# A change to a kernel

A Trainium2 kernel in raw Bass. Each change is traced through the code before it is run; then its result is given, and at the end why.

## The inputs

From the reference program:

~~~python
kernel_name = 'mk_conv_seq_d4_conv_nchw256_r4_f172ab'
~~~

The reference program's inputs, by name, type and shape:

~~~text
x: float32 [8, 64, 16, 16]
L0_conv_Wq: float32 [8, 64]
L0_conv_bq: float32 [8]
L0_conv_Wk: float32 [8, 64]
L0_conv_bk: float32 [8]
L0_conv_Wv: float32 [32, 64]
L0_conv_bv: float32 [32]
L0_conv_Wo: float32 [64, 32]
L0_conv_bo: float32 [64]
L0_conv_gamma: float32 [1]
L1_conv_Wq: float32 [8, 64]
L1_conv_bq: float32 [8]
L1_conv_Wk: float32 [8, 64]
L1_conv_bk: float32 [8]
L1_conv_Wv: float32 [64, 64]
L1_conv_bv: float32 [64]
L2_conv_gamma0: float32 [64]
L2_conv_beta0: float32 [64]
L2_conv_w0: float32 [64, 64, 3, 3]
L2_conv_gamma1: float32 [64]
L2_conv_beta1: float32 [64]
L2_conv_w1: float32 [64, 64, 3, 3]
L3_conv_weight: float32 [4, 4, 16]
L3_conv_bias: float32 [4, 16]
~~~

## The kernel

This version passes the check below. Parts that the changes do not touch are left out, as marked.

~~~python
from contextlib import ExitStack
import concourse.bass as bass
import numpy as np
from concourse import mybir
F32 = mybir.dt.float32
F16 = mybir.dt.float16
BF16 = mybir.dt.bfloat16
U32 = mybir.dt.uint32
ALU = mybir.AluOpType
ACT = mybir.ActivationFunctionType
AX = mybir.AxisListType
P = 128
B, C, H, W = 8, 64, 16, 16
G = 2
PAIRS = B // G
N = H * W
CH = N // P
FREE = PAIRS * N
LAYERS = 2
ITERS = LAYERS * PAIRS
CQ = C // 8
CV = C // 2
PARTS = ((0, 0), (0, 1), (1, 0), (1, 1), (0, 2), (2, 0), (1, 2), (2, 1))
SPLIT = 3
BLOCK = 32
PART_ROWS = (0, 64, 96)
TAPS = 9
HALF = 512
Q = 4
CJ = C // Q
NTOT = B * N
BN_EPS = 1e-5
M2 = 2
WARM = (4, 6, 2, 4, 1, 13)
LEAD = 5
WARM_START = (6, 3, 4)
E_MIN = 3.2e-19
# ... lines 38 to 41 left out
P_COLS = P_W3 + Q * Q
K_ID = 0
K_M2 = K_ID + P
K_FIRST = K_M2 + 1
K_AVG = K_FIRST
K_DIF = K_AVG + P
K_REP = K_DIF + P
K_ONES = K_REP + P
K_MASKJ = K_ONES + P
K_HOT = K_MASKJ + C
K_EXPO = K_HOT + Q
K_EPSN = K_EXPO + Q
K_OWN = K_EPSN + Q * Q
K_COLS = K_OWN + G * P
A_P0, A_V0, A_O0, A_P1, A_V1 = (P * n for n in range(5))
A_COLS = 5 * P
def constants():
# ... lines 59 to 62 left out
    k[:, K_ID:K_ID + P] = np.eye(P)
    k[:, K_AVG:K_AVG + P] = 0.5 * same_c
    k[:, K_DIF:K_DIF + P] = np.where(same_c, np.where(same_g, 0.5, -0.5), 0)
    k[:, K_REP:K_REP + P] = (part[:, None] % CJ == part[None, :] % CJ) / NTOT
    k[:, K_ONES:K_ONES + P] = 1.0 / (P * C * TAPS)
    k[:, K_MASKJ:K_MASKJ + C] = part[:, None] % CJ == part[None, :C] % CJ
    k[:, K_HOT:K_HOT + Q] = (part[:, None] % C) // CJ == np.arange(Q)
    k[:, K_EXPO] = -0.5
    k[:, K_EXPO + 1:K_EXPO + Q] = -0.5 * k[:, K_HOT + 1:K_HOT + Q]
    k[:, K_EPSN:K_EPSN + Q * Q] = (BN_EPS * NTOT / G * k[:, K_HOT:K_HOT + Q, None]
                                   * np.eye(Q)).reshape(P, Q * Q)
    k[:, K_M2] = -2.0
    for g in range(G):
        k[:, K_OWN + g * P:K_OWN + (g + 1) * P] = same_c * (part[:, None] // C == g)
    return k
def selectors():
    out = np.zeros((P, 3, P), np.float16)
    out[:, 0] = np.eye(P)
    for g in range(G):
        for n, pair in enumerate(PARTS):
            for o in range(2):
                for ch in range(CQ):
                    row = PART_ROWS[pair[o]] + (o * G + g) * CQ + ch
                    out[row, 1 + o, g * C + n * CQ + ch] = 1.0
    return out
def build(nc, x, attn_w, params, consts, select, conv_w, out):
    with ExitStack() as ctx:
        def sb(name, shape, dt=F32):
            return ctx.enter_context(nc.sbuf_tensor(name, shape, dt))
        def sem(name):
            return ctx.enter_context(nc.semaphore(name))
        xs = [sb(f"x{n}", [P, FREE]) for n in range(LAYERS + 1)]
        aw = sb("aw", [P, A_COLS])
        prm = sb("prm", [P, P_COLS])
        kst = sb("kst", [P, K_COLS])
        half = sb("half", [P, 3, P], F16)
        cw = [sb(f"cw{n}", [P, TAPS, C]) for n in range(2)]
        wv0 = sb("wv0", [P, P])
        const0 = sb("const0", [P, 1])
        gbo = sb("gbo", [P, 1])
        cut = sb("cut", [P, ITERS, N])
        qk = sb("qk", [P, ITERS, 2, N], BF16)
        vt = sb("vt", [P, 2, CH, P])
        negmax = sb("negmax", [P, 2, G * CH])
        total = sb("total", [P, 2, G * CH])
        lntot = sb("lntot", [P, 2, G * CH])
        shift = sb("shift", [P, 2, CH, P])
        shift_t = sb("shift_t", [P, 2, N], BF16)
        ones16 = sb("ones16", [P, P], BF16)
        probs = sb("probs", [P, 2, G, CH, N])
        stats = [sb(f"stats{n}", [P, 6 * k]) for n, k in ((0, PAIRS), (1, PAIRS))]
        mv = [sb(f"mv{n}", [P, 2]) for n in range(2)]
        npre = sb("npre", [P, 1])
        act_sum = sb("act_sum", [P, 1])
        tap_all = sb("tap_all", [P, C])
        nxm = sb("nxm", [P, 1])
        nscale = sb("nscale", [P, 1])
        rstd = [sb(f"rstd{n}", [P, 1]) for n in range(2)]
        bn_s = [sb(f"bn_s{n}", [P, 1]) for n in range(2)]
        bn_b = [sb(f"bn_b{n}", [P, 1]) for n in range(2)]
        gb_max, gb_room, pow2, ipow2 = (sb(name, [P, 2]) for name in ("gb_max", "gb_room", "pow2", "ipow2"))
        gb = sb("gb", [P, 2, 2])
        sign = [sb(f"sign{n}", [P, TAPS, C]) for n in range(2)]
        taps = [sb(f"taps{n}", [P, TAPS, C], BF16) for n in range(2)]
        wabs = [sb(f"wabs{n}", [P, 1]) for n in range(2)]
        e_floor, einv, eps1 = (sb(name, [P, 1]) for name in ("e_floor", "einv", "eps1"))
        emean = sb("emean", [P, 2])
        zn = [sb(f"zn{n}", [P, 2, N]) for n in range(2)]
        lnvar = [sb(f"lnvar{n}", [P, 1]) for n in range(2)]
        act32 = sb("act32", [P, FREE])
        base = sb("base", [P, N])
        hi = [sb(f"hi{n}", [P, PAIRS, H, W], F16) for n in range(2)]
        lo = [sb(f"lo{n}", [P, PAIRS, H, W], F16) for n in range(2)]
        xc = sb("xc", [P, FREE])
        yc = sb("yc", [P, FREE])
        yt = sb("yt", [P, FREE // P, G, C])
        gmask = sb("gmask", [P, Q, CJ])
        cov = sb("cov", [P, Q])
        cov_q = sb("cov_q", [P, Q, Q])
        dmean = sb("dmean", [P, 1])
        sums = sb("sums", [P, PAIRS])
        sum_all = sb("sum_all", [P, 1])
        sum_q = sb("sum_q", [P, Q])
        means = sb("means", [P, Q])
        zc = sb("zc", [P, FREE])
        dd = sb("dd", [P, Q, Q])
        roots = sb("roots", [P, Q - 1])
        lnp, lnp1 = sb("lnp", [P, 1]), sb("lnp1", [P, 1])
        hot01 = [sb(f"hot01{n}", [P, Q]) for n in range(2)]
        tt = sb("tt", [P, Q, 2 * Q])
        upd = sb("upd", [P, Q, 2 * Q])
        inv = sb("inv", [P, Q - 1])
        piv = sb("piv", [P, 1])
        prod = sb("prod", [P, Q, Q])
        coef = sb("coef", [P, Q])
        final_w = sb("final_w", [P, Q, CJ])
        res = sb("res", [P, FREE])
        both = ctx.enter_context(nc.psum_tensor("both", [P, 2, HALF], F32))
        banks = [both[:, n - 2] if n in (2, 3) else
                 ctx.enter_context(nc.psum_tensor(f"bank{n}", [P, HALF], F32)) for n in range(8)]
        GROUPS = 6 * PAIRS
        pb_rep, pb_v, pb_pv = banks[0], banks[1], banks[3]
        pb_s, pb_t = [banks[n] for n in (2, 4, 5)], banks[6:8]
        pb_conv = [[banks[n] for n in ns] for ns in ((0, 1, 4, 5), (6, 7, 2, 0))]
        pb_small = banks[3]
        pb_e = banks[6]
        pb_yt = banks[4:8]
        pb_gram = banks[1]
        pb_out = [[banks[n] for n in ns] for ns in ((6, 7), (4, 5), (2, 0), (1, 3))]
        PIECES = tuple((k, first) for k in (0, 2) for first in (0, P))
        pb_warm = banks[6]
        pb_q = banks[1]
        pb_mean = banks[7]
        R_COL = 64
        pb_taps = banks[7][:, N:N + C]
        pb_pivot = banks[1][:, N:N + 1]
        pb_bias = banks[4]
        pb_means = banks[2]
        x_in = [sem(f"x_in{n}") for n in range(PAIRS)]
        p0_in, vo0_in, aw1_in = sem("p0_in"), sem("vo0_in"), sem("aw1_in")
        prm_in, id_in, half_in, kst_in = sem("prm_in"), sem("id_in"), sem("half_in"), sem("kst_in")
        cw_in = [sem(f"cw_in{n}") for n in range(2)]
        wv0_mm, wv0_set, const0_set = sem("wv0_mm"), sem("wv0_set"), sem("const0_set")
        gbo_set = sem("gbo_set")
        proj_mm, part0_out = sem("proj_mm"), sem("part0_out")
# ... lines 188 to 199 left out
        sign_out, taps_out = sem("sign_out"), sem("taps_out")
        wabs_out, e_mm = sem("wabs_out"), sem("e_mm")
        emean_out, floor_out, einv_out, eps_out = (sem("emean_out"), sem("floor_out"), sem("einv_out"),
                                                   sem("eps_out"))
# ... lines 204 to 230 left out
        def x_of(i):
            lay, b = divmod(i, PAIRS)
            return xs[lay][:, b * N:(b + 1) * N]
        def wait_x(eng, i):
            if i < PAIRS:
                eng.wait_ge(x_in[i], 16)
            else:
                eng.wait_ge(x_out, i - PAIRS + 1)
        def mixed(i):
            return pb_pv[:, 0:N] if i < ITERS - 1 else pb_rep[:, 0:N]
        def rows_of(i):
            return pb_s[(2 * i + 1) % 3][:, 0:N]
        def lanes(g):
            return slice(g * C, (g + 1) * C)
        def quarter(q):
            return slice(q * N, (q + 1) * N)
        def proj(i):
            return {1: banks[7], 3: pb_v}.get(i, pb_pv)[:, N:2 * N]
        def bias_of(i):
            return P_BQK0 if i < PAIRS else P_BQK1
        def tops(t):
            return t.bitcast(BF16)[:, 1::2]
        def shifts_of(i, part):
            return shift[:, i % 2].rearrange("p u (g c) -> p g u c", g=G)[:, :, :, part]
        def shift_tops(i, part):
            view = shift[:, i % 2].bitcast(BF16)
            return view.rearrange("p u (g c) -> p g u c", g=G)[:, :, :, 2 * part + 1]
        def kept(d, size):
            return slice(max(0, -d), size - max(0, d))
        def shifted(d, size):
            return slice(max(0, d), size + min(0, d))
        def result(n, g):
            first = n * N + g * P
            return res[:, first:first + P]
        def img(ap):
            return ap.rearrange("p (r w) -> p r w", r=H)
        @block.sync
        def _(sp):
# ... lines 269 to 276 left out
            for n in range(2):
                sp.dma_start(cw[n][:], conv_w[n].rearrange("p (t c) -> p t c", t=TAPS)).then_inc(cw_in[n], 16)
            sp.dma_start(kst[:, K_FIRST:], consts[:, K_FIRST:]).then_inc(kst_in, 16)
            for n in range(len(PIECES) - 1):
# ... lines 281 to 285 left out
        def _(pool):
            nc.gpsimd.memset(shift[:], 0.0).then_inc(shift_set, 1)
            nc.gpsimd.memset(ones16[:], 1.0).then_inc(ones16_set, 1)
            def parts1(i):
                pool.wait_ge(part0_out, i + 1)
                pool.wait_ge(part1_out, i)
                some = cut[PART_ROWS[1]:P, i]
                nc.gpsimd.tensor_tensor(some, some, tops(some), ALU.subtract).then_inc(part1_out, 1)
            def parts2(i):
                pool.wait_ge(part1_out, i + 1)
                pool.wait_ge(part2_out, i)
                some = cut[PART_ROWS[2]:P, i]
                nc.gpsimd.tensor_tensor(some, some, tops(some), ALU.subtract).then_inc(part2_out, 1)
# ... lines 299 to 350 left out
            nc.gpsimd.tensor_scalar(base[:], x_of(ITERS - 1), prm[:, P_BV1:P_BV1 + 1], 1.0,
                                    ALU.add, ALU.mult).then_inc(base_out, 1)
            pool.wait_ge(base_out, 1)
            shifts(6)
# ... lines 355 to 357 left out
            def tap_values(n):
                pool.wait_ge(sign_out, n + 1)
                pool.wait_ge(pow2_out, 1)
                nc.gpsimd.tensor_scalar(taps[n][:], sign[n][:], pow2[:, n:n + 1], 1.0,
                                        ALU.mult, ALU.mult).then_inc(taps_out, 1)
                pool.wait_ge(taps_out, n + 1)
            tap_values(0)
            tap_values(1)
            def epsilon():
# ... lines 367 to 374 left out
                nc.gpsimd.tensor_tensor(stats[1][:, M2:M2 + 1], stats[1][:, M2:M2 + 1], eps1[:],
                                        ALU.add).then_inc(eps1_set, 1)
                nc.gpsimd.tensor_scalar(nscale[:], emean[:, 1:2], -1.0 / N, 1.0, ALU.mult, ALU.mult).then_inc(pivot_set, 1)
                nc.gpsimd.tensor_scalar(nxm[:], mv[0][:, 0:1], -1.0, 1.0, ALU.mult, ALU.mult).then_inc(pivot_set, 1)
# ... lines 379 to 383 left out
                nc.gpsimd.tensor_tensor(bn_s[n][:], gb[:, n, 0:1], rstd[n][:], ALU.mult).then_inc(scale_out, 1)
                pool.wait_ge(scale_out, n + 1)
                nc.gpsimd.tensor_tensor(bn_b[n][:], mv[n][:, 0:1], bn_s[n][:], ALU.mult).then_inc(shift_part, 1)
                pool.wait_ge(shift_part, n + 1)
                nc.gpsimd.tensor_tensor(bn_b[n][:], gb[:, n, 1:2], bn_b[n][:], ALU.subtract).then_inc(shift0_set, 1)
                pool.wait_ge(shift0_set, n + 1)
                if n == 0:
                    epsilon()
            pool.wait_ge(pre_out, 1)
            for q in (1, 3):
                nc.gpsimd.tensor_scalar(xc[:, quarter(q)], xs[LAYERS][:, quarter(q)], npre[:], 1.0,
                                        ALU.add, ALU.mult).then_inc(xc_pool, 1)
            pool.wait_ge(xc_pool, 2)
            pivot = tt[:].rearrange("p i r -> p (i r)")[:, ::2 * Q + 1]
            def power(j):
                nc.gpsimd.tensor_tensor(roots[:, j:j + 1], pivot[:, j:j + 1], kst[:, K_EXPO + j:K_EXPO + j + 1],
                                        ALU.pow).then_inc(root_out, 1)
                pool.wait_ge(root_out, 1 if j == 0 else 2)
            pool.wait_ge(a_out, 1)
            power(0)
            nc.gpsimd.tensor_scalar(hot01[0][:], hot, roots[:, 0:1], 1.0, ALU.mult, ALU.mult).then_inc(hot_pool, 1)
            pool.wait_ge(hot_pool, 1)
            pool.wait_ge(pivot_out, 2)
            power(2)
        @block.scalar
        def _(act):
            act.dma_start(aw[:, A_P0:A_V0], attn_w[:, A_P0:A_V0]).then_inc(p0_in, 16)
            act.dma_start(aw[:, A_V0:A_P1], attn_w[:, A_V0:A_P1]).then_inc(vo0_in, 16)
            nc.scalar.preload_act_table_set("natural_log_exp_and_others")
            act.wait_ge(prm_in, 16)
            def first_bias():
                nc.scalar.activation(gbo[:], prm[:, P_BO:P_BO + 1], ACT.Identity,
                                     scale=prm[:, P_GAMMA:P_GAMMA + 1]).then_inc(gbo_set, 1)
            def value_weights():
                act.wait_ge(wv0_mm, 1)
                nc.scalar.activation(wv0[:], pb_e[:, 0:P], ACT.Identity,
                                     scale=prm[:, P_GAMMA:P_GAMMA + 1]).then_inc(wv0_set, 1)
            def value_bias():
                act.wait_ge(gbo_set, 1)
                nc.scalar.activation(const0[:], pb_e[:, P:P + 1], ACT.Identity, scale=prm[:, P_GAMMA:P_GAMMA + 1],
                                     bias=gbo[:]).then_inc(const0_set, 1)
            def first_values():
                act.wait_ge(v_mm, 1)
                act.wait_ge(part0_out, PAIRS)
                nc.scalar.activation(vt[:, 0], pb_v[:, 0:CH * P].rearrange("p (t c) -> p t c", t=CH),
                                     ACT.Identity).then_inc(v_out, 1)
            def totals(i, g, halves=range(CH)):
                if i >= 2:
                    act.wait_ge(shift_out, i - 1)
                act.wait_ge(max_out, 2 * i + g + 1)
                for t in halves:
                    n = g * CH + t
                    part = pb_s[(2 * i + g) % 3][:, t * N:(t + 1) * N]
                    nc.scalar.activation(part, part, ACT.Exp,
                                         bias=negmax[:, i % 2, n:n + 1],
                                         accum_out=total[:, i % 2, n:n + 1]).then_inc(total_out, 1)
            def logs(i):
                act.wait_ge(total_out, 4 * i + 4)
                nc.scalar.activation(lntot[:, i % 2, :], total[:, i % 2, :], ACT.Ln).then_inc(ln_out, 1)
            def signs(n):
                act.wait_ge(cw_in[n], 16)
                nc.scalar.activation(sign[n][:], cw[n][:], ACT.Sign).then_inc(sign_out, 1)
            def exps(i, images=range(G)):
                if i >= 2:
                    act.wait_ge(pv_mm, i - 1)
                for g in images:
                    act.wait_ge(t_mm, 2 * i + g + 1)
                    nc.scalar.activation(probs[:, i % 2, g], pb_t[g][:].rearrange("p (t n) -> p t n", t=CH),
                                         ACT.Exp).then_inc(exp_out, 1)
            def shift_rows(i):
                act.wait_ge(rows_mm, i + 1)
                if i >= 2:
                    act.wait_ge(t_mm, 2 * (i - 1))
                nc.scalar.activation(shift_t[:, i % 2, :], rows_of(i), ACT.Identity).then_inc(rows_out, 1)
            first_bias()
            value_weights()
            value_bias()
            act.wait_ge(rep_mm, 1)
            nc.scalar.activation(qk[:, 0, 1], pb_s[2][:, 0:N], ACT.Identity).then_inc(k0_out, 1)
            totals(0, 0)
            totals(0, 1)
            logs(0)
            first_values()
            totals(1, 0)
            totals(1, 1)
            logs(1)
            exps(0)
            totals(2, 0)
            totals(2, 1)
            logs(2)
            exps(1)
            totals(3, 0)
            shift_rows(2)
            totals(3, 1)
            logs(3)
            exps(2)
            shift_rows(3)
            totals(4, 0)
            totals(4, 1)
            logs(4)
            exps(3)
            shift_rows(4)
            totals(5, 0)
            totals(5, 1)
            logs(5)
            exps(4)
            totals(6, 0)
            totals(6, 1)
            logs(6)
            exps(5)
            totals(7, 0)
            totals(7, 1)
            logs(7)
            exps(6)
            exps(7)
            signs(0)
            signs(1)
            act.wait_ge(last_stats, 1)
            nc.scalar.activation(xs[LAYERS][:, quarter(PAIRS - 1)], mixed(ITERS - 1), ACT.Identity).then_inc(x_last, 1)
            act.wait_ge(x_last, 1)
            for n in range(2):
                if n == 1:
                    act.wait_ge(tap_mm, 1)
                    nc.scalar.activation(tap_all[:], pb_taps, ACT.Identity).then_inc(tap_sum_out, 1)
                act.wait_ge(var_out, n + 1)
                nc.scalar.activation(lnvar[n][:], mv[n][:, 1:2], ACT.Ln).then_inc(lnvar_out, 1)
                act.wait_ge(lnvar_out, n + 1)
                nc.scalar.activation(rstd[n][:], lnvar[n][:], ACT.Exp, scale=-0.5).then_inc(rstd_out, 1)
                act.wait_ge(rstd_out, n + 1)
                for q in range(2):
                    act.wait_ge(z_out, 2 * n + q + 1)
                    out_hi = hi[n][:, q].rearrange("p r w -> p (r w)")
                    if n == 1 and q == 1:
                        nc.scalar.activation(out_hi, zn[n][:, q], ACT.Relu, scale=rstd[n][:], bias=gb[:, n, 1:2],
                                             accum_out=act_sum[:]).then_inc(hi_act, 1)
                    else:
                        nc.scalar.activation(out_hi, zn[n][:, q], ACT.Relu, scale=rstd[n][:],
                                             bias=gb[:, n, 1:2]).then_inc(hi_act, 1)
                act.wait_ge(shift0_set, n + 1)
                for q in range(2, PAIRS):
                    if n == 1:
                        act.wait_ge(lo_out, q + 1)
                    src = xs[LAYERS][:, quarter(q)] if n == 0 else pb_conv[0][q][:, 0:N]
                    nc.scalar.activation(act32[:, quarter(q)], src, ACT.Relu, scale=bn_s[n][:],
                                         bias=bn_b[n][:]).then_inc(act_out, 1)
                if n == 0:
                    act.wait_ge(e_mm, 1)
                    nc.scalar.activation(emean[:], pb_mean[:, 0:2], ACT.Identity).then_inc(emean_out, 1)
            act.wait_ge(pivot_mm, 1)
            act.wait_ge(pivot_set, 2)
            nc.scalar.activation(npre[:], pb_pivot, ACT.Identity, scale=nscale[:],
                                 bias=nxm[:]).then_inc(pre_out, 1)
            act.wait_ge(pre_out, 1)
            for q in range(0, PAIRS, 2):
                nc.scalar.activation(xc[:, quarter(q)], xs[LAYERS][:, quarter(q)], ACT.Identity,
                                     bias=npre[:]).then_inc(xc_out, 1)
            for q in range(PAIRS - 1):
                act.wait_ge(yt_mm, q + 1)
                nc.scalar.activation(yt[:, 2 * q:2 * q + 2],
                                     pb_yt[q][:, 0:2 * P].rearrange("p (k g c) -> p k g c", k=2, g=G),
                                     ACT.Identity).then_inc(yt_out, 1)
            act.wait_ge(sum_mm, 1)
            nc.scalar.activation(dmean[:], pb_bias[:, 0:1], ACT.Identity, scale=-2.0 / NTOT).then_inc(dmean_out, 1)
            act.wait_ge(dmean_out, 1)
            for q in range(2):
                nc.scalar.activation(zc[:, quarter(q)], yc[:, quarter(q)], ACT.Identity,
                                     bias=dmean[:]).then_inc(zc_out, 1)
            act.wait_ge(pivot_out, 1)
            nc.scalar.activation(lnp1[:], tt[:, 1, 1:2], ACT.Ln).then_inc(lnp1_out, 1)
            act.wait_ge(lnp1_out, 1)
            nc.scalar.activation(roots[:, 1:2], lnp1[:], ACT.Exp,
                                 scale=kst[:, K_EXPO + 1:K_EXPO + 2]).then_inc(root1_out, 1)
            act.wait_ge(root1_out, 1)
            act.wait_ge(hot_pool, 1)
            nc.scalar.activation(hot01[1][:], hot01[0][:], ACT.Identity, scale=roots[:, 1:2]).then_inc(hot_out, 1)
            act.wait_ge(pivot_out, Q - 1)
            nc.scalar.activation(lnp[:], tt[:, Q - 1, Q - 1:Q], ACT.Ln).then_inc(lnp_out, 1)
            act.wait_ge(lnp_out, 1)
            nc.scalar.activation(piv[:], lnp[:], ACT.Exp, scale=kst[:, K_EXPO + Q - 1:K_EXPO + Q]).then_inc(piv_out, 1)
# ... lines 563 to 573 left out
        def _(pe):
            mm = nc.tensor.matmul
            ident = kst[:, K_ID:K_ID + P]
            def value_weights():
                pe.wait_ge(vo0_in, 16)
                pe.wait_ge(prm_in, 16)
                mm(pb_e[:, 0:P], aw[0:C, A_V0:A_V0 + P], aw[0:C, A_O0:A_O0 + P], start=True, stop=True)
                mm(pb_e[:, P:P + 1], aw[0:C, A_O0:A_O0 + P], prm[0:C, P_BV0:P_BV0 + 1],
                   start=True, stop=True).then_inc(wv0_mm, 1)
            one = nc.const_aps.tensor(1.0, (P, 1), BF16)
            filler, filled = one.to_broadcast([P, P]), one.to_broadcast([P, HALF])
            def keep_warm(count, bank=pb_warm):
                for _ in range(count):
                    for h in range(2):
                        mm(bank[lanes(h)], filler[:, lanes(h)], filled, start=True, stop=True)
            def project(i):
                wait_x(pe, i)
                if i in (0, PAIRS):
                    pe.wait_ge(p0_in if i == 0 else aw1_in, 16)
                if i >= 2:
                    pe.wait_ge(part0_out, i - 1 if i < PAIRS else i)
                w = A_P0 if i < PAIRS else A_P1
                for h in range(2):
                    last = mm(proj(i)[lanes(h)], aw[:, w + h * C:w + (h + 1) * C], x_of(i), start=True, stop=True)
                last.then_inc(proj_mm, 1)
            def replicate(i):
# ... lines 600 to 605 left out
                for o in range(2):
                    for h in range(2):
                        to = pb_s[2][lanes(h), 0:N] if i == 0 and o == 1 else pb_rep[lanes(h), o * N:(o + 1) * N]
                        last = mm(to, half[:, 1 + o, lanes(h)], tops(cut[:, i]),
                                  start=True, stop=True)
                last.then_inc(rep_mm, 1)
            def values(i):
# ... lines 613 to 618 left out
                for t in range(CH):
                    for h in range(2):
                        cols = t * P + h * C
                        last = mm(pb_v[lanes(h), t * P:(t + 1) * P], x_of(i)[:, cols:cols + C], wv,
                                  start=True, stop=True)
                last.then_inc(v_mm, 1)
            def scores(i):
# ... lines 626 to 634 left out
                for t in range(CH):
                    for g in range(G):
                        rows = slice(C * g, C * (g + 1))
                        last = mm(pb_s[(2 * i + g) % 3][:, t * N:(t + 1) * N], qk[rows, i, 0, t * P:(t + 1) * P],
                                  qk[rows, i, 1, :], start=True, stop=True)
                        if t == CH - 1:
                            last.then_inc(s_mm, 1)
            def scores_t(i):
                if i == 0:
                    pe.wait_ge(part0_out, 2)
                    pe.wait_ge(ones16_set, 1)
                    pe.wait_ge(const0_set, 1)
                else:
                    pe.wait_ge(exp_out, 2 * i)
                for t in range(CH):
                    for g in range(G):
                        rows = slice(C * g, C * (g + 1))
                        mm(pb_t[g][:, t * N:(t + 1) * N], qk[rows, i, 1, t * P:(t + 1) * P],
                           qk[rows, i, 0, :], start=(t == 0), stop=False, skip_group_check=True)
            def add_shifts(i):
                pe.wait_ge(rows_out, i + 1)
                for g in range(G):
                    rows = slice(C * g, C * (g + 1))
                    mm(pb_t[g][:].rearrange("p (t n) -> p t n", t=CH), ones16[rows, :],
                       shift_t[rows, i % 2, :].unsqueeze(1).to_broadcast([C, CH, N]),
                       start=False, stop=True, skip_group_check=True).then_inc(t_mm, 1)
            def shifts_to_rows(i):
                pe.wait_ge(shift_out, i + 1)
                tops = shift[:, i % 2].bitcast(BF16)
                for u in range(CH):
                    for h in range(2):
                        last = mm(rows_of(i)[lanes(h), u * P:(u + 1) * P], tops[:, u, P * h + 1:P * (h + 1):2],
                                  half[:, 0, :], start=True, stop=True)
                last.then_inc(rows_mm, 1)
            def last_shortcut():
                pe.wait_ge(base_out, 1)
                pe.wait_ge(id_in, 16)
                pe.wait_ge(qk_out, ITERS)
                for h in range(2):
                    mm(mixed(ITERS - 1)[lanes(h)], ident[:, lanes(h)], base[:], start=True, stop=False,
                       skip_group_check=True)
            def mix(i):
                pe.wait_ge(v_out, i + 1)
# ... lines 678 to 758 left out
            def combine(n, some):
                cols = slice(some.start * 6, some.stop * 6)
                for other in range(2):
                    for g in range(G):
                        h = 1 - g if other else g
                        own = K_OWN + g * P + h * C
                        last = mm(both[lanes(h), 1 - other, cols], kst[lanes(g), own:own + C],
                                  stats[n][lanes(g), cols], start=True, stop=True)
                if some.stop == PAIRS:
                    last.then_inc(comb_mm, 1)
            order = [4] + [k for k in range(TAPS) if k != 4]
            def inputs_ready(n, q, part):
                if part == 1:
                    pe.wait_ge(lo_out, n * PAIRS + q + 1)
                elif q < 2:
                    pe.wait_ge(hi_act, 2 * n + q + 1)
                else:
                    pe.wait_ge(hi_dve, 2 * n + q - 1)
            def conv_tap(n, q, part, k):
# ... lines 778 to 781 left out
                for g in range(G):
                    to = 1 - g if q % 2 else g
                    last = mm(img(pb_conv[n][q][lanes(to), 0:N])[:, kept(dy, H), kept(dx, W)],
                              taps[n][lanes(g), tap, :],
                              (hi, lo)[part][n][lanes(g), q, shifted(dy, H), shifted(dx, W)],
                              start=(part == 0 and k == 0), stop=(part == 1 and k == TAPS - 1),
                              skip_group_check=True)
                if part == 1 and k == TAPS - 1:
                    last.then_inc(conv_mm, 1)
            def conv_steps(n, steps):
                runs = [[(q, part, k) for q in range(first, PAIRS, 2) for part in range(2) for k in range(TAPS)]
                        for first in range(2)]
                for at in steps:
                    if at < len(runs[0]):
                        conv_tap(n, *runs[0][at])
                    if at >= LEAD:
                        conv_tap(n, *runs[1][at - LEAD])
            STEPS = 2 * 2 * TAPS + LEAD
            def transposed(q):
                pe.wait_ge(yc_out, q + 1)
                for k in range(2):
                    col = (2 * q + k) * P
                    last = nc.tensor.transpose(pb_yt[q][:, k * P:(k + 1) * P], yc[:, col:col + P], ident)
                last.then_inc(yt_mm, 1)
            def gram(q):
                if q == PAIRS - 1:
                    pe.wait_ge(yt_dve, 1)
                else:
                    pe.wait_ge(yt_out, q + 1)
                for k in range(2 * q, 2 * q + 2):
                    for g in range(G):
                        last = mm(pb_gram[lanes(g), 0:C], yt[:, k, g, 0:C], yt[:, k, g, :],
                                  start=(k == 0), stop=(k == FREE // P - 1), skip_group_check=True)
                if q == PAIRS - 1:
                    last.then_inc(gram_mm, 1)
# ... lines 817 to 821 left out
            combine(0, range(PAIRS - 1, PAIRS))
            pe.wait_ge(wabs_out, 2)
            for n in range(2):
                last = mm(pb_mean[:, n:n + 1], kst[:, K_ONES:K_ONES + P], wabs[n][:],
                          start=True, stop=True)
            last.then_inc(e_mm, 1)
            keep_warm(WARM[1], pb_q)
# ... lines 829 to 831 left out
            pe.wait_ge(eps1_set, 1)
            pe.wait_ge(stats_out, PAIRS - 1)
            combine(1, range(PAIRS - 1))
            pe.wait_ge(stats_out, PAIRS)
            combine(1, range(PAIRS - 1, PAIRS))
            pe.wait_ge(taps_out, 2)
            for k in range(TAPS):
                last = mm(pb_taps, half[:, 0, :], taps[1][:, k, :], start=(k == 0), stop=(k == TAPS - 1))
            last.then_inc(tap_mm, 1)
            keep_warm(WARM[3])
            pe.wait_ge(z_out, 3)
            mm(pb_small[:, R_COL:R_COL + Q * Q], kst[:, K_REP:K_REP + P], kst[:, K_EPSN:K_EPSN + Q * Q],
               start=True, stop=False, skip_group_check=True)
            pivot_at = 2 * TAPS
            conv_steps(1, range(pivot_at))
            pe.wait_ge(tap_sum_out, 1)
            pe.wait_ge(hi_act, 4)
            for g in range(G):
                last = mm(pb_pivot[lanes(g)], tap_all[lanes(0)], act_sum[lanes(0)], start=True, stop=True)
            last.then_inc(pivot_mm, 1)
            conv_steps(1, range(pivot_at, STEPS))
            for q in range(PAIRS):
                transposed(q)
            for q in range(PAIRS):
                gram(q)
            pe.wait_ge(sum_out, 1)
            mm(pb_means[:, 0:Q], kst[:, K_REP:K_REP + P], sum_q[:], start=True, stop=True).then_inc(means_mm, 1)
            mm(pb_bias[:, 0:1], kst[:, K_AVG:K_AVG + P], sum_all[:], start=True, stop=True).then_inc(sum_mm, 1)
            keep_warm(WARM[4])
            pe.wait_ge(cov_out, 1)
            mm(pb_small[:, R_COL:R_COL + Q * Q], kst[:, K_REP:K_REP + P],
               cov_q[:].rearrange("p i r -> p (i r)"), start=False, stop=True,
               skip_group_check=True).then_inc(cov_mm, 1)
            keep_warm(WARM[5])
            pe.wait_ge(fw_out, 1)
            weights = final_w[:].rearrange("p q j -> p (q j)")
            for n, (k, first) in enumerate(PIECES):
                pe.wait_ge(zc_out, k + 2)
                for g in range(G):
                    for half_out in range(2):
                        at = (k + half_out) * N + first
                        last = mm(pb_out[n][g][lanes(half_out), 0:P], weights[lanes(g)],
                                  zc[lanes(g), at:at + P], start=True, stop=True)
                    last.then_inc(fin_mm, 1)
        @block.vector
        def _(dve):
            ve = nc.vector
            steps = [0]
            def step(ins):
                ins.then_inc(dve_step, 1)
                steps[0] += 1
                dve.wait_ge(dve_step, steps[0])
            dve.wait_ge(prm_in, 16)
            def powers_of_two():
                both_gb = prm[:, P_BNG0:P_BNG0 + 4].rearrange("p (n k) -> p n k", n=2)
                step(ve.tensor_reduce(gb_max[:], both_gb, AX.X, ALU.max, apply_absolute_value=True))
                step(ve.tensor_scalar(gb_room[:], gb_max[:], 1e-30, 1.0 / FP16_ROOM, ALU.max, ALU.mult))
                step(ve.tensor_scalar(pow2[:].bitcast(U32), gb_room[:].bitcast(U32), 0x7F800000, None,
                                      ALU.bitwise_and))
                ve.reciprocal(ipow2[:], pow2[:]).then_inc(pow2_out, 1)
                dve.wait_ge(pow2_out, 1)
                step(ve.tensor_tensor(gb[:], both_gb, ipow2[:].unsqueeze(2).to_broadcast([P, 2, 2]), ALU.mult))
            def weight_sum(n):
                dve.wait_ge(cw_in[n], 16)
                ve.tensor_reduce(wabs[n][:], cw[n][:], AX.XY, ALU.add,
                                 apply_absolute_value=True).then_inc(wabs_out, 1)
            def maxima(i, g):
                if i >= 2:
                    dve.wait_ge(shift_out, i - 1)
                dve.wait_ge(s_mm, 2 * i + g + 1)
                ve.tensor_reduce(negmax[:, i % 2, g * CH:(g + 1) * CH],
                                 pb_s[(2 * i + g) % 3][:].rearrange("p (t n) -> p t n", t=CH),
                                 AX.X, ALU.max, negate=True).then_inc(max_out, 1)
            def first_parts(i):
                dve.wait_ge(proj_mm, i + 1)
                if i == 3:
                    dve.wait_ge(v_mm, 1)
                bias = bias_of(i)
                ve.tensor_scalar(cut[:, i], proj(i), prm[:, bias:bias + 1], None, ALU.add).then_inc(part0_out, 1)
            def later_parts(i):
                dve.wait_ge(part0_out, i + 1)
                some = cut[PART_ROWS[1]:P, i]
                ve.tensor_tensor(some, some, tops(some), ALU.subtract).then_inc(part1_out, 1)
                dve.wait_ge(part1_out, i + 1)
                some = cut[PART_ROWS[2]:P, i]
                ve.tensor_tensor(some, some, tops(some), ALU.subtract).then_inc(part2_out, 1)
            def queries_keys(i):
                dve.wait_ge(rep_mm, i + 1)
                if i == 0:
                    ve.tensor_copy(qk[:, 0, 0], pb_rep[:, 0:N]).then_inc(qk_out, 1)
                else:
                    ve.tensor_copy(qk[:, i].rearrange("p o n -> p (o n)"), pb_rep[:]).then_inc(qk_out, 1)
            def values_out(i):
                dve.wait_ge(v_mm, i + 1)
                if i >= 2:
                    dve.wait_ge(pv_mm, i - 1)
                ve.tensor_copy(vt[:, i % 2],
                               pb_v[:, 0:CH * P].rearrange("p (t c) -> p t c", t=CH)).then_inc(v_out, 1)
            def shift_rows(i):
                dve.wait_ge(rows_mm, i + 1)
                if i >= 2:
                    dve.wait_ge(t_mm, 2 * (i - 1))
                ve.tensor_copy(shift_t[:, i % 2, :], rows_of(i)).then_inc(rows_out, 1)
            def add_shortcut(i):
                lay, b = divmod(i, PAIRS)
                dve.wait_ge(pv_mm, i + 1)
                if i == 0:
                    dve.wait_ge(const0_set, 1)
                const = const0[:] if lay == 0 else prm[:, P_BV1:P_BV1 + 1]
                cols = slice(b * N, (b + 1) * N)
                ve.scalar_tensor_tensor(xs[lay + 1][:, cols], mixed(i), const, xs[lay][:, cols],
                                        ALU.add, ALU.add).then_inc(x_out, 1)
            def statistics(b):
                dve.wait_ge(x_out, ITERS - PAIRS + b + 1)
                some = stats[0][:, 6 * b:6 * b + 6]
                ve.bn_stats(some, xs[LAYERS][:, b * N:(b + 1) * N]).then_inc(stats0_out if b else stats0_raw, 1)
                if b == 0:
                    dve.wait_ge(stats0_raw, 1)
                    ve.tensor_scalar(some[:, M2:M2 + 1], some[:, M2:M2 + 1], BN_EPS * PAIRS * N, None,
                                     ALU.add).then_inc(stats0_out, 1)
            powers_of_two()
            first_parts(0)
            later_parts(0)
            first_parts(1)
            queries_keys(0)
            first_parts(2)
            maxima(0, 0)
            maxima(0, 1)
            queries_keys(1)
            first_parts(3)
            maxima(1, 0)
            maxima(1, 1)
            queries_keys(2)
            shift_rows(0)
            maxima(2, 0)
            maxima(2, 1)
            queries_keys(3)
            shift_rows(1)
            add_shortcut(0)
            values_out(1)
            maxima(3, 0)
            first_parts(4)
            values_out(2)
            maxima(3, 1)
            add_shortcut(1)
            queries_keys(4)
            first_parts(5)
            maxima(4, 0)
            maxima(4, 1)
            values_out(3)
            add_shortcut(2)
            queries_keys(5)
            first_parts(6)
            maxima(5, 0)
            maxima(5, 1)
            add_shortcut(3)
            queries_keys(6)
            first_parts(7)
            maxima(6, 0)
            maxima(6, 1)
            values_out(4)
            shift_rows(5)
            queries_keys(7)
            values_out(5)
            maxima(7, 0)
            maxima(7, 1)
            shift_rows(6)
            add_shortcut(4)
            values_out(6)
            statistics(0)
            add_shortcut(5)
            shift_rows(7)
            values_out(7)
            weight_sum(0)
            statistics(1)
            add_shortcut(6)
            weight_sum(1)
            statistics(2)
            dve.wait_ge(pv_mm, ITERS)
            ve.bn_stats(stats[0][:, 6 * 3:], mixed(ITERS - 1)).then_inc(last_stats, 1)
            ve.tensor_copy(tt[:, :, Q:2 * Q],
                           prm[:, P_W3:P_W3 + Q * Q].rearrange("p (i r) -> p i r", i=Q)).then_inc(w3_set, 1)
            dve.wait_ge(last_stats, 1)
            dve.wait_ge(kst_in, 16)
            def flat(t, n, q):
                return t[n][:, q].rearrange("p r w -> p (r w)")
            def first_line(n, q):
                ve.tensor_scalar(act32[:, quarter(q)], zn[n][:, q], rstd[n][:], gb[:, n, 1:2],
                                 ALU.mult, ALU.add).then_inc(line_out, 1)
            def first_low(n, q):
                dve.wait_ge(line_out, 2 * n + q + 1)
                dve.wait_ge(hi_act, 2 * n + q + 1)
                ve.scalar_tensor_tensor(flat(lo, n, q), act32[:, quarter(q)], 0.0, flat(hi, n, q),
                                        ALU.max, ALU.subtract).then_inc(lo_out, 1)
            def later_inputs(n, q):
                dve.wait_ge(act_out, 2 * n + q - 1)
                ve.tensor_copy(flat(hi, n, q), act32[:, quarter(q)]).then_inc(hi_dve, 1)
                dve.wait_ge(hi_dve, 2 * n + q - 1)
                ve.tensor_tensor(flat(lo, n, q), act32[:, quarter(q)], flat(hi, n, q),
                                 ALU.subtract).then_inc(lo_out, 1)
            def conv0_statistics(q):
                dve.wait_ge(conv_mm, q + 1)
                ve.bn_stats(stats[1][:, 6 * q:6 * q + 6], pb_conv[0][q][:, 0:N]).then_inc(stats_out, 1)
            for n in range(2):
                dve.wait_ge(comb_mm, n + 1)
                ve.bn_aggr(mv[n][:], both[:, :, 0:GROUPS]).then_inc(var_out, 1)
                dve.wait_ge(var_out, n + 1)
                for q in range(2):
                    src = xs[LAYERS][:, quarter(q)] if n == 0 else pb_conv[0][q][:, 0:N]
                    ve.tensor_scalar(zn[n][:, q], src, mv[n][:, 0:1], gb[:, n, 0:1], ALU.subtract,
                                     ALU.mult).then_inc(z_out, 1)
                dve.wait_ge(rstd_out, n + 1)
                dve.wait_ge(z_out, 2 * n + 2)
                first_line(n, 0)
                if n == 0:
                    first_line(0, 1)
                    first_low(0, 0)
                    first_low(0, 1)
                    later_inputs(0, 2)
                    later_inputs(0, 3)
                    for q in range(PAIRS):
                        conv0_statistics(q)
                else:
                    first_low(1, 0)
                    first_line(1, 1)
                    first_low(1, 1)
                    for q in range(2, PAIRS):
                        later_inputs(1, q)
            dve.wait_ge(emean_out, 1)
            for q in range(PAIRS):
                dve.wait_ge(conv_mm, PAIRS + q + 1)
                dve.wait_ge(xc_pool if q % 2 else xc_out, q // 2 + 1)
                ve.scalar_tensor_tensor(yc[:, quarter(q)], pb_conv[1][q][:, 0:N], emean[:, 1:2],
                                        xc[:, quarter(q)], ALU.mult, ALU.add,
                                        accum_out=sums[:, q:q + 1]).then_inc(yc_out, 1)
            dve.wait_ge(yc_out, PAIRS)
            step(ve.tensor_reduce(sum_all[:], sums[:], AX.X, ALU.add))
            ve.tensor_scalar(sum_q[:], hot, sum_all[:], None, ALU.mult).then_inc(sum_out, 1)
            dve.wait_ge(yt_mm, PAIRS)
            ve.tensor_copy(yt[:, 6:8], pb_yt[3][:, 0:2 * P].rearrange("p (k g c) -> p k g c", k=2, g=G)).then_inc(yt_dve, 1)
            dve.wait_ge(gram_mm, 1)
            step(ve.tensor_tensor(gmask[:].rearrange("p q j -> p (q j)"), pb_gram[:, 0:C],
                                  kst[:, K_MASKJ:K_MASKJ + C], ALU.mult))
            step(ve.tensor_reduce(cov[:, 0:Q], gmask[:], AX.X, ALU.add))
            ve.tensor_tensor(cov_q[:], cov[:].unsqueeze(1).to_broadcast([P, Q, Q]),
                             hot.unsqueeze(2).to_broadcast([P, Q, Q]),
# ... lines 1078 to 1087 left out
            def products(j):
                left, cols = Q - 1 - j, 2 * Q - 1 - j
                row = tt[:, j:j + 1, j + 1:].to_broadcast([P, left, cols])
                lij = tt[:, j, j + 1:Q].unsqueeze(2).to_broadcast([P, left, cols])
                return tt[:, j + 1:, j + 1:], upd[:, j + 1:, j + 1:], row, lij
# ... lines 1093 to 1096 left out
            for j in range(1, Q - 1):
# ... lines 1098 to 1103 left out
                ve.scalar_tensor_tensor(below, some, inv[:, j:j + 1], below,
                                        ALU.mult, ALU.add).then_inc(pivot_out, 1)
            dve.wait_ge(pivot_out, Q - 1)
            dve.wait_ge(hot_out, 1)
            dve.wait_ge(root_out, 2)
            step(ve.scalar_tensor_tensor(prod[:], tt[:, :, Q:2 * Q].rearrange("p i r -> p r i"), roots[:, Q - 2:Q - 1],
                                         hot01[1][:].unsqueeze(1).to_broadcast([P, Q, Q]), ALU.mult, ALU.mult))
            step(ve.tensor_reduce(coef[:], prod[:], AX.X, ALU.add))
            dve.wait_ge(piv_out, 1)
            ve.scalar_tensor_tensor(final_w[:], kst[:, K_MASKJ:K_MASKJ + C].rearrange("p (q j) -> p q j", q=Q),
                                    piv[:], coef[:].unsqueeze(2).to_broadcast([P, Q, CJ]),
                                    ALU.mult, ALU.mult).then_inc(fw_out, 1)
            for n in range(len(PIECES)):
                dve.wait_ge(fin_mm, 2 * n + 2)
                ve.tensor_scalar(result(n, 1), pb_out[n][1][:, 0:P], prm[:, P_BIAS3:P_BIAS3 + 1], None,
                                 ALU.add).then_inc(res_dve, 1)
def kernel(**inputs):
    import concourse.bacc as bacc
    from concourse.bass_utils import run_bass_kernel_spmd
    a = {name: np.asarray(v) for name, v in inputs.items()}
    def halves(m):
        return np.concatenate([m, m], axis=0)
    def diagonal(m, rows=C):
        out = np.zeros((P, P), m.dtype)
        out[0:m.shape[0], 0:m.shape[1]] = m
        out[rows:rows + m.shape[0], C:C + m.shape[1]] = m
        return out
    x = a["x"].reshape(G, PAIRS, C, N).transpose(0, 2, 1, 3).reshape(P, FREE)
    def projection(wq, wk):
        out = np.zeros((P, P // BLOCK, 2, G, CQ), wq.dtype)
        for g in range(G):
            rows = slice(g * C, (g + 1) * C)
            out[rows, :, 0, g] = wq.T[:, None, :]
            out[rows, :, 1, g] = wk.T[:, None, :]
        return out.reshape(P, P)
# ... lines 1139 to 1155 left out
    params[:, P_W3:P_W3 + Q * Q] = np.concatenate([w3] * (G * Q), axis=0)
    conv_w = [halves(a[f"L2_conv_w{n}"].reshape(C, C, TAPS).transpose(1, 2, 0).reshape(C, TAPS * C))
              for n in range(2)]
    nc = bacc.Bacc("TRN2", target_bir_lowering=False, num_devices=1)
# ... lines 1160 to 1163 left out
    t = {name: nc.dram_tensor(name, v.shape, mybir.dt.from_np(v.dtype), kind="ExternalInput").ap()
         for name, v in arrays.items()}
    out = nc.dram_tensor("out", (P, FREE), F32, kind="ExternalOutput").ap()
# ... lines 1167 to 1174 left out
~~~

## The check

Each version is built for the chip and then run in the instruction-level simulator with its race detector on. The run must end, and the outputs must be finite and agree with the reference within bounds. A version can fail by a data race, a semaphore race, a deadlock, NaN or inf, wrong values, a read of memory that it has not written, or a refusal by the build. The simulator fills memory that was never written with NaN and refuses most reads of bytes that still belong to an earlier tile.

## Change 1, to the kernel above

~~~diff
--- before.py
+++ after.py
@@ -122,6 +122,7 @@
         bn_b = [sb(f"bn_b{n}", [P, 1]) for n in range(2)]
         gb_max, gb_room, pow2, ipow2 = (sb(name, [P, 2]) for name in ("gb_max", "gb_room", "pow2", "ipow2"))
         gb = sb("gb", [P, 2, 2])
+        mag = [sb(f"mag{n}", [P, TAPS, C]) for n in range(2)]
         sign = [sb(f"sign{n}", [P, TAPS, C]) for n in range(2)]
         taps = [sb(f"taps{n}", [P, TAPS, C], BF16) for n in range(2)]
         wabs = [sb(f"wabs{n}", [P, 1]) for n in range(2)]
@@ -443,6 +444,9 @@
             def signs(n):
                 act.wait_ge(cw_in[n], 16)
                 nc.scalar.activation(sign[n][:], cw[n][:], ACT.Sign).then_inc(sign_out, 1)
+            def magnitudes(n):
+                act.wait_ge(cw_in[n], 16)
+                nc.scalar.activation(mag[n][:], cw[n][:], ACT.Abs, accum_out=wabs[n][:]).then_inc(wabs_out, 1)
             def exps(i, images=range(G)):
                 if i >= 2:
                     act.wait_ge(pv_mm, i - 1)
@@ -495,8 +499,10 @@
             totals(7, 1)
             logs(7)
             exps(6)
+            magnitudes(0)
             exps(7)
             signs(0)
+            magnitudes(1)
             signs(1)
             act.wait_ge(last_stats, 1)
             nc.scalar.activation(xs[LAYERS][:, quarter(PAIRS - 1)], mixed(ITERS - 1), ACT.Identity).then_inc(x_last, 1)
@@ -891,10 +897,6 @@
                 ve.reciprocal(ipow2[:], pow2[:]).then_inc(pow2_out, 1)
                 dve.wait_ge(pow2_out, 1)
                 step(ve.tensor_tensor(gb[:], both_gb, ipow2[:].unsqueeze(2).to_broadcast([P, 2, 2]), ALU.mult))
-            def weight_sum(n):
-                dve.wait_ge(cw_in[n], 16)
-                ve.tensor_reduce(wabs[n][:], cw[n][:], AX.XY, ALU.add,
-                                 apply_absolute_value=True).then_inc(wabs_out, 1)
             def maxima(i, g):
                 if i >= 2:
                     dve.wait_ge(shift_out, i - 1)
@@ -1002,10 +1004,8 @@
             add_shortcut(5)
             shift_rows(7)
             values_out(7)
-            weight_sum(0)
             statistics(1)
             add_shortcut(6)
-            weight_sum(1)
             statistics(2)
             dve.wait_ge(pv_mm, ITERS)
             ve.bn_stats(stats[0][:, 6 * 3:], mixed(ITERS - 1)).then_inc(last_stats, 1)
~~~

### Trace

1. The diff, hunk by hunk.
   - Hunk 1 adds SBUF tensors `mag0` and `mag1`, each [P, 9, 64] F32.
   - Hunk 2 adds the ScalarE helper `magnitudes(n)`: it waits `cw_in[n]` ≥ 16, reads `cw[n]`, writes `mag[n]` and, through `accum_out`, `wabs[n]`, then increments `wabs_out` by 1.
   - Hunk 3 calls `magnitudes(0)` between `exps(6)` and `exps(7)`, and `magnitudes(1)` between `signs(0)` and `signs(1)`.
   - Hunk 4 removes the VectorE helper `weight_sum`.
   - Hunk 5 removes its two calls, around `statistics(1)` and `add_shortcut(6)`.

2. Space. Each `mag` takes 9·64·4 = 2304 bytes per partition, 4608 in all. Does it still fit? The printed tensors, in bytes: `xs` 3·4096 = 12288; `aw` 2560; `kst` is K_OWN + 256 columns, where K_OWN = 128+1+4·128+64+4+4+16 = 729, so 985 columns, 3940; `half` 768; `cw` 4608; `wv0` 512; `cut` 8·256·4 = 8192; `qk` 8·2·256·2 = 8192; `vt` 2048; `shift` 2048; `shift_t` 1024; `ones16` 256; `probs` 2·2·2·256·4 = 8192; `sign` 4608; `taps` 2304; `zn` 4096; `act32` 4096; `base` 1024; `hi` and `lo` 4·2048 = 8192; `xc`, `yc`, `zc`, `res` 16384; `yt` 8·128·4 = 4096; `tap_all` 256. The sum is near 100 KB with the small tensors, far below roughly 208 KiB usable. Space closes.

3. Operands. `mag[n][:]` and `cw[n][:]` are both [128, 9, 64] F32 in SBUF, matching shapes. `wabs[n]` is [P, 1] F32, as `total[..., n:n+1]` and `act_sum` are for other accumulator outputs. The Trainium skill says the accumulator output adds the fp32 results along the free dim, so a 3-D view gives one value over 576 elements, which is what `AX.XY` gave. Does a multi-dimensional free pattern reset per row? The output has one column, and nothing printed gives the accumulator a per-row form.

4. Does the accumulator start from zero? The kernel's `total` and `act_sum` use `accum_out` with no prior clearing, each written once per slot use; `total` is rewritten for i ≥ 2 and `logs` takes its value as a fresh sum. `wabs[n]` has a single writer now and is never preset; `act_sum` is never preset either, so an additive meaning would already have failed there. That suspicion is answered by those uses.

5. Table set. The kernel calls `preload_act_table_set("natural_log_exp_and_others")`, and ACT.Abs is new. The Trainium skill states that cheap functions, abs among them, appear in every set as filler. `ACT.Sign`, `Relu` and `Identity` already run beside Exp and Ln. Abs needs no switch.

6. Semaphore `wabs_out`. Before, VectorE incremented it twice; now ScalarE does, from `magnitudes(0)` and `magnitudes(1)`. The printed waiter is `pe.wait_ge(wabs_out, 2)` before the two `pb_mean` matmuls, needing both. Total is 2, one engine increments, ScalarE is strict FIFO; both completions are needed at 2, so order does not matter. Any waiter at 1 would lie in unseen lines; none is printed.

7. Deadlock? Tensor waits at `wabs_out` ≥ 2 after `combine(0, range(PAIRS - 1, PAIRS))`. ScalarE reaches `magnitudes(1)` after `exps(7)`, which needs `t_mm` 16 and `pv_mm` 6, both issued by the tensor queue during attention, earlier than that wait. `magnitudes(0)` itself waits only on the `cw[0]` DMA, 16 from sync with no dependence printed. No cycle arises.

8. Waits lost with the removed block. `weight_sum` had VectorE wait `cw_in[n]`. Does any later VectorE instruction read `cw`? The printed VectorE code has no other mention of `cw`; `sign` and `taps` are read by Pool through `sign_out`. Nothing else leaned on it.

9. New neighbours. `magnitudes(0)` sits between `exps(6)` and `exps(7)`; it touches none of `probs`, `pb_t` or `total`. `magnitudes(1)` and `signs(1)` both read `cw[1]`, read against read. `mag` is never read, and each is written once.

10. Readers of `wabs`: the matmul moving operand `wabs[n][:]`, covered by the wait of 2, provided the increment covers the accumulator write. `total_out` relies on the same attachment before `logs` reads `total`, and `hi_act` 4 before `act_sum[lanes(0)]` is read. Value: sum of |w| over 576, same as before to fp32 rounding; `K_ONES` scales it to the mean and only positive sums enter, so no cancellation.

11. Weighing. The riskiest new access is the matmul's read of `wabs[n]` from a ScalarE accumulator write; `pe.wait_ge(wabs_out, 2)` closes it. Remaining doubt lies in unseen lines with another `wabs_out` wait and in the builder's handling of Abs. No fault was found; the forecast is a pass.

Verdict before the run: it passes the check (chance of passing: 91 in 100).

### Result

The version passed the check. It also gave the right result on a Trainium2 chip.

## Why change 1 passed

A near version failed with a data race:

~~~text
RaceCondition: Single-core race (core 0)
READ(cw0) without proper synchronization with prior op WRITE(cw0) that updates cw_in0 to 16, but this READ only waited on cw_in0 >= 0. The prior op is SDMA packets on HWDGE queue of SP (qSPDynamicHW) engines 0,1,2,3,4,5,6,7,8,9,10,11,12,13,14,15 (#8 on engine 0).
Prior Instruction I-60 :  SP DMACopy out=[dt.float32@cw0_set:[[576, 128], [1, 576]]] in=[dt.float32@conv_w0_set:[[576, 128], [1, 576]]] queue=qSPDynamicHW mode=Copy oob_is_err=True cce_op=AluOpType.bypass single_packet=False ant_dge_precooked=True  update:S[cw_in0]+=16
[cut]
~~~

From that version to this one:

~~~diff
--- before.py
+++ after.py
@@ -446,4 +446,5 @@
                 nc.scalar.activation(sign[n][:], cw[n][:], ACT.Sign).then_inc(sign_out, 1)
             def magnitudes(n):
+                act.wait_ge(cw_in[n], 16)
                 nc.scalar.activation(mag[n][:], cw[n][:], ACT.Abs, accum_out=wabs[n][:]).then_inc(wabs_out, 1)
             def exps(i, images=range(G)):
~~~

The riskiest place is the moved read of `cw[n]`. In the earlier kernel `weight_sum` read it on VectorE behind its own `dve.wait_ge(cw_in[n], 16)`. Now `magnitudes(n)` reads it on ScalarE, and each call stands before `signs(n)`, whose wait therefore comes too late to cover it. The line that holds is `act.wait_ge(cw_in[n], 16)` inside `magnitudes`.

The near version lacks only that line. Its message names READ(cw0) against the SP DMA that writes `cw0` and updates `cw_in0` to 16, with the read having "only waited on cw_in0 >= 0". No earlier ScalarE instruction printed waits on `cw_in[0]`. The message names `cw0` alone; `magnitudes(1)` likely had the same gap, since only `signs(1)`, later in the queue, waits on `cw_in[1]`.

The rule comes from the DMA page of the Trainium skill and from the message: only the full 16 means that all the data has landed.

On the output side, `wabs[n]` is read by TensorE after `pe.wait_ge(wabs_out, 2)`, and ScalarE makes exactly two increments. `mag[n]` has no printed reader.

The trace in hindsight. The forecast was right. Steps 6 and 10 close the output side: two increments meet `pe.wait_ge(wabs_out, 2)`. The `cw` wait is named in steps 1 and 7, but no step says that it must stand in `magnitudes` because `signs(n)` comes later; step 11 ranks the `wabs` read as riskiest instead.

Step 8 is false in "`sign` and `taps` are read by Pool": Pool reads `sign` and writes `taps[n]`, which TensorE reads.

Step 7's "earlier than that wait" rests on left-out TensorE lines. The pass settles for this kernel the doubts on the 3-D `accum_out`, on Abs in the builder and on an unseen `wabs_out` wait; the chip run agrees.

To carry over. When a read of a DMA-loaded buffer moves to another engine, check that the new engine waits for that DMA's full 16 before the read, unless its earlier waits already cover that DMA directly or through another engine, and that the wait is not merely in a later instruction of its queue.
